# Finer pacing of the GpSimd embedding gathers against the one-hot table matmuls

A Trainium2 kernel in raw Bass, reviewed for correctness before it was run.

## The reference

~~~python
import numpy as np
import jax
import jax.numpy as jnp
def _softmax(x, axis=-1):
    return jax.nn.softmax(x, axis=axis)
def _gelu(x):
    return jax.nn.gelu(x, approximate=True)
def _silu(x):
    return jax.nn.silu(x)
def _sigmoid(x):
    return jax.nn.sigmoid(x)
def _layernorm(x, axis=-1, eps=1e-05):
    m = jnp.mean(x, axis=axis, keepdims=True)
    v = jnp.var(x, axis=axis, keepdims=True)
    return (x - m) / jnp.sqrt(v + eps)
def _scatter_add(tgt, idx, src, axis=0):
    return tgt.at[idx].add(src)
def _segment_sum(src, seg, n):
    return jax.ops.segment_sum(src, seg, n)
kernel_name = 'mk_dlrm_tower_d1_rec_r8_eea472'
def setup_inputs(seed: int=0):
    np.random.seed(seed)
    _w = jnp.asarray
    def _rec_inputs():
        import jax
        import jax.numpy as jnp
        _tk = jax.random.key(seed)
        ids = jnp.stack([jax.random.randint(jax.random.fold_in(_tk, 200 + f), (512,), 0, v, jnp.int32) for f, v in enumerate([125000, 1000, 1000, 1000, 1250, 1000, 12500, 1000, 12500, 1250, 1250, 1250, 12500, 12500, 12500, 12500, 1000, 1250, 1000, 1000, 1000, 12500, 1000, 12500, 1250, 1250])], axis=1)
        tbl_0 = 0.05 * jax.random.normal(jax.random.fold_in(_tk, 500 + 0), (125000, 128), jnp.float32)
        tbl_1 = 0.05 * jax.random.normal(jax.random.fold_in(_tk, 500 + 1), (1000, 128), jnp.float32)
        tbl_2 = 0.05 * jax.random.normal(jax.random.fold_in(_tk, 500 + 2), (1000, 128), jnp.float32)
        tbl_3 = 0.05 * jax.random.normal(jax.random.fold_in(_tk, 500 + 3), (1000, 128), jnp.float32)
        tbl_4 = 0.05 * jax.random.normal(jax.random.fold_in(_tk, 500 + 4), (1250, 128), jnp.float32)
        tbl_5 = 0.05 * jax.random.normal(jax.random.fold_in(_tk, 500 + 5), (1000, 128), jnp.float32)
        tbl_6 = 0.05 * jax.random.normal(jax.random.fold_in(_tk, 500 + 6), (12500, 128), jnp.float32)
        tbl_7 = 0.05 * jax.random.normal(jax.random.fold_in(_tk, 500 + 7), (1000, 128), jnp.float32)
        tbl_8 = 0.05 * jax.random.normal(jax.random.fold_in(_tk, 500 + 8), (12500, 128), jnp.float32)
        tbl_9 = 0.05 * jax.random.normal(jax.random.fold_in(_tk, 500 + 9), (1250, 128), jnp.float32)
        tbl_10 = 0.05 * jax.random.normal(jax.random.fold_in(_tk, 500 + 10), (1250, 128), jnp.float32)
        tbl_11 = 0.05 * jax.random.normal(jax.random.fold_in(_tk, 500 + 11), (1250, 128), jnp.float32)
        tbl_12 = 0.05 * jax.random.normal(jax.random.fold_in(_tk, 500 + 12), (12500, 128), jnp.float32)
        tbl_13 = 0.05 * jax.random.normal(jax.random.fold_in(_tk, 500 + 13), (12500, 128), jnp.float32)
        tbl_14 = 0.05 * jax.random.normal(jax.random.fold_in(_tk, 500 + 14), (12500, 128), jnp.float32)
        tbl_15 = 0.05 * jax.random.normal(jax.random.fold_in(_tk, 500 + 15), (12500, 128), jnp.float32)
        tbl_16 = 0.05 * jax.random.normal(jax.random.fold_in(_tk, 500 + 16), (1000, 128), jnp.float32)
        tbl_17 = 0.05 * jax.random.normal(jax.random.fold_in(_tk, 500 + 17), (1250, 128), jnp.float32)
        tbl_18 = 0.05 * jax.random.normal(jax.random.fold_in(_tk, 500 + 18), (1000, 128), jnp.float32)
        tbl_19 = 0.05 * jax.random.normal(jax.random.fold_in(_tk, 500 + 19), (1000, 128), jnp.float32)
        tbl_20 = 0.05 * jax.random.normal(jax.random.fold_in(_tk, 500 + 20), (1000, 128), jnp.float32)
        tbl_21 = 0.05 * jax.random.normal(jax.random.fold_in(_tk, 500 + 21), (12500, 128), jnp.float32)
        tbl_22 = 0.05 * jax.random.normal(jax.random.fold_in(_tk, 500 + 22), (1000, 128), jnp.float32)
        tbl_23 = 0.05 * jax.random.normal(jax.random.fold_in(_tk, 500 + 23), (12500, 128), jnp.float32)
        tbl_24 = 0.05 * jax.random.normal(jax.random.fold_in(_tk, 500 + 24), (1250, 128), jnp.float32)
        tbl_25 = 0.05 * jax.random.normal(jax.random.fold_in(_tk, 500 + 25), (1250, 128), jnp.float32)
        _rk = jax.random.fold_in(_tk, 7)
        r_bottom_output = -0.000520686 + 1.00062 * jax.random.normal(jax.random.fold_in(_rk, 101), (512, 128), jnp.float32)
        W_top1 = 0.0456912 * jax.random.normal(jax.random.fold_in(_tk, 801), (479, 512), jnp.float32)
        W_top2 = 0.0441942 * jax.random.normal(jax.random.fold_in(_tk, 802), (512, 256), jnp.float32)
        W_top3 = 0.0625 * jax.random.normal(jax.random.fold_in(_tk, 803), (256, 1), jnp.float32)
        b_top1 = jnp.zeros((512,), jnp.float32)
        b_top2 = jnp.zeros((256,), jnp.float32)
        return (r_bottom_output, ids, tbl_0, tbl_1, tbl_2, tbl_3, tbl_4, tbl_5, tbl_6, tbl_7, tbl_8, tbl_9, tbl_10, tbl_11, tbl_12, tbl_13, tbl_14, tbl_15, tbl_16, tbl_17, tbl_18, tbl_19, tbl_20, tbl_21, tbl_22, tbl_23, tbl_24, tbl_25, W_top1, b_top1, W_top2, b_top2, W_top3)
    r_bottom_output, ids, tbl_0, tbl_1, tbl_2, tbl_3, tbl_4, tbl_5, tbl_6, tbl_7, tbl_8, tbl_9, tbl_10, tbl_11, tbl_12, tbl_13, tbl_14, tbl_15, tbl_16, tbl_17, tbl_18, tbl_19, tbl_20, tbl_21, tbl_22, tbl_23, tbl_24, tbl_25, W_top1, b_top1, W_top2, b_top2, W_top3 = _rec_inputs()
    def _L0_rec_setup():
        import jax, jax.numpy as jnp
        import numpy as np
        NUM_FEATURES = 27
        _TRIU_I, _TRIU_J = np.triu_indices(NUM_FEATURES, k=1)
        key = jax.random.key(seed)
        k1, k2 = jax.random.split(key)
        bottom_output = jax.random.normal(k1, (2048, 128), dtype=jnp.float32)
        embeddings = jax.random.normal(k2, (2048, 26, 128), dtype=jnp.float32)
        return {'bottom_output': bottom_output, 'embeddings': embeddings}
    _L0_rec_all = _L0_rec_setup()
    _L0_rec_in = {k: v for k, v in _L0_rec_all.items() if k in ()}
    del _L0_rec_all
    return {'r_bottom_output': r_bottom_output, 'ids': ids, 'tbl_0': tbl_0, 'tbl_1': tbl_1, 'tbl_2': tbl_2, 'tbl_3': tbl_3, 'tbl_4': tbl_4, 'tbl_5': tbl_5, 'tbl_6': tbl_6, 'tbl_7': tbl_7, 'tbl_8': tbl_8, 'tbl_9': tbl_9, 'tbl_10': tbl_10, 'tbl_11': tbl_11, 'tbl_12': tbl_12, 'tbl_13': tbl_13, 'tbl_14': tbl_14, 'tbl_15': tbl_15, 'tbl_16': tbl_16, 'tbl_17': tbl_17, 'tbl_18': tbl_18, 'tbl_19': tbl_19, 'tbl_20': tbl_20, 'tbl_21': tbl_21, 'tbl_22': tbl_22, 'tbl_23': tbl_23, 'tbl_24': tbl_24, 'tbl_25': tbl_25, 'W_top1': W_top1, 'b_top1': b_top1, 'W_top2': W_top2, 'b_top2': b_top2, 'W_top3': W_top3}
def reference(r_bottom_output, ids, tbl_0, tbl_1, tbl_2, tbl_3, tbl_4, tbl_5, tbl_6, tbl_7, tbl_8, tbl_9, tbl_10, tbl_11, tbl_12, tbl_13, tbl_14, tbl_15, tbl_16, tbl_17, tbl_18, tbl_19, tbl_20, tbl_21, tbl_22, tbl_23, tbl_24, tbl_25, W_top1, b_top1, W_top2, b_top2, W_top3):
    import jax
    import jax.numpy as jnp
    def _L0_rec_ref(bottom_output, embeddings):
        import jax, jax.numpy as jnp
        import numpy as np
        NUM_FEATURES = 27
        _TRIU_I, _TRIU_J = np.triu_indices(NUM_FEATURES, k=1)
        all_emb = jnp.concatenate([bottom_output[:, None, :], embeddings], axis=1)
        gram = jnp.einsum('bfd,bgd->bfg', all_emb, all_emb)
        return gram[:, _TRIU_I, _TRIU_J]
    e = jnp.stack([tbl_0[ids[:, 0]], tbl_1[ids[:, 1]], tbl_2[ids[:, 2]], tbl_3[ids[:, 3]], tbl_4[ids[:, 4]], tbl_5[ids[:, 5]], tbl_6[ids[:, 6]], tbl_7[ids[:, 7]], tbl_8[ids[:, 8]], tbl_9[ids[:, 9]], tbl_10[ids[:, 10]], tbl_11[ids[:, 11]], tbl_12[ids[:, 12]], tbl_13[ids[:, 13]], tbl_14[ids[:, 14]], tbl_15[ids[:, 15]], tbl_16[ids[:, 16]], tbl_17[ids[:, 17]], tbl_18[ids[:, 18]], tbl_19[ids[:, 19]], tbl_20[ids[:, 20]], tbl_21[ids[:, 21]], tbl_22[ids[:, 22]], tbl_23[ids[:, 23]], tbl_24[ids[:, 24]], tbl_25[ids[:, 25]]], axis=1)
    z = _L0_rec_ref(r_bottom_output, e)
    z = z.reshape(z.shape[0], -1)
    h = jnp.concatenate([z, r_bottom_output], axis=1)
    h = jnp.maximum(h @ W_top1 + b_top1, 0.0)
    h = jnp.maximum(h @ W_top2 + b_top2, 0.0)
    y = h @ W_top3
    return y
_drawn_inputs = setup_inputs
def setup_inputs(seed=0):
    import zlib
    import numpy as np
    out = dict(_drawn_inputs(seed))
    spreads = {'b_top1': (0.0, 0.1), 'b_top2': (0.0, 0.1)}
    factors = {}
    for name, (base, spread) in spreads.items():
        noise = np.random.default_rng([zlib.crc32(name.encode()), seed]).standard_normal(out[name].shape)
        drawn = base * np.exp(spread * noise) if base else spread * noise
        out[name] = jnp.asarray(drawn.astype(out[name].dtype))
    for name, factor in factors.items():
        out[name] = (out[name] * factor).astype(out[name].dtype)
    return out
~~~

## The kernel before

This version passed the check below.

~~~python
import concourse.bass as bass
from concourse import mybir
from contextlib import ExitStack
P = 128
B = 512
T = B // P
D = 128
NF = 27
FP = 32
NJ = 4
Q = P // NJ
HALF = NF // 2 + 1
NBLK = 3
H1, H2 = 512, 256
C1, C2 = H1 // P, H2 // P
ONEHOT = [1, 2, 3, 5, 7, 16, 18, 19, 20, 22, 24]
GATHER = [f for f in range(26) if f not in ONEHOT]
NO = len(ONEHOT)
NG = len(GATHER)
CUT = NBLK * 4
TURN_SLOTS = [*range(1, CUT), *range(HALF, HALF + NG + 1 - CUT)]
HOT_SLOTS = [CUT, CUT + 1, NF - 2, NF - 1, *range(HALF + NG + 1 - CUT, NF - 2)]
SLOTS = [0] + [None] * (NF - 1)
for _n, _s in enumerate(TURN_SLOTS):
    SLOTS[_s] = GATHER[_n] + 1
for _n, _s in enumerate(HOT_SLOTS):
    SLOTS[_s] = ONEHOT[_n] + 1
ROWS = [*range(NF), CUT, CUT + 1, NF - 1, NF - 1, CUT + 1]
PAIR_ROWS = {0: [(CUT, 2, (0, 1)), (NF, 2, (0, 1)), (NF + 4, 1, (1,))], 1: [(NF - 2, 2, (0, 1)), (NF + 2, 2, (1, 1))]}
COPIES = {1: (0, 0), 2: (0, 1), 3: (1, 0), 4: (0, 2), 6: (1, 1)}
OP = 125
ORS = [8] * 10 + [10]
OR = max(ORS)
HALF_OF = [r // 2 for r in ORS]
BEFORE = [sum(ORS[:i]) for i in range(NO + 1)]
NPAIRS = (NO + 1) // 2
TB = 4
_cuts = [0, TB, 2 * TB, CUT - 1, NG - 1, NG]
BATCHES = list(zip(_cuts[:-1], _cuts[1:]))
NBT = len(BATCHES)
PACE = {4 + 3 * n: ("hot", n) for n in range(1, NO + 1)}
PACE.update({42: ("gram", 1), 43: ("gram", 2), 45: ("gram", 3), 47: ("gram", 4), 49: ("l1", 1), 51: ("l1", 2),
             53: ("l2", 1), 54: ("gram", 5), 56: ("l1", 3), 58: ("l1", 4)})
NBANK = 2
NTBL = 3
NPAIR = 3
WARM = 20
GH = 16
NH = Q // GH
GB = GH // 2
GW = HALF
def steps():
    hot = [("hot", i) for i in range(NO)]
    turn = [[("turn", t, n) for n in range(NBT)] for t in range(T)]
    gram = [[("gram", t, h) for h in range(NH)] for t in range(T)]
    l1 = [[("l1", t, g) for g in range(2)] for t in range(T)]
    l2 = [[("l2", t, m) for m in range(C2)] for t in range(T)]
    merge, l3 = ([(layer, t) for t in range(T)] for layer in ("merge", "l3"))
    early = turn[0] + turn[1][:4]
    out = hot[:2]
    for n, x in enumerate(hot[2:]):
        out += early[n:n + 1] + [x]
    out += early[NO - 2:] + turn[1][4:]
    out += [turn[2][0], *gram[0], merge[0], gram[1][0], turn[2][1], turn[2][2], gram[1][1], merge[1]]
    out += [l1[0][0], turn[2][3], l1[0][1], turn[2][4], ("bottom", 1), *l2[0], gram[2][0], l3[0]]
    out += [l1[1][0], turn[3][0], l1[1][1], gram[2][1], merge[2], turn[3][1], *l2[1], turn[3][2], ("bottom", 2), l3[1]]
    out += [l1[2][0], turn[3][3], l1[2][1], turn[3][4], ("bottom", 3)]
    return out + [*gram[3], merge[3], ("rest", T - 1), *l2[2], ("last", T - 1), l3[2], *l2[3], l3[3]]
STEPS = steps()
L1_ENDS = [("l1", t, 1) for t in range(T - 1)] + [("last", T - 1)]
TURNS = [x for x in STEPS if x[0] == "turn"]
HOT_END = STEPS.index(("hot", NO - 1))
TAKERS = ["act" if STEPS.index(x) < HOT_END or x[2] != 3 else "dve" for x in TURNS]
def column(s, row):
    if row < NF:
        c = s if s < row < s + HALF else s + HALF
        return c if c != row else None
    if row < NF + 3:
        return s if ROWS[row] == NF - 1 else s + HALF
    if s == 0:
        return CUT
    return CUT + 1 if s == 1 and ROWS[row] == NF - 1 else None
def pair_place():
    places = []
    for a in range(4):
        for b in range(NBLK):
            for row in range(FP):
                c = column(4 * b + a, row)
                if c is not None:
                    i, j = sorted((SLOTS[ROWS[row]], SLOTS[c]))
                    places.append((FP * a + row, b, i * NF - i * (i + 1) // 2 + j - i - 1))
    return places
def tower(nc, bottom, ids, ids_t, tbls, hot_tbls, w1p, w1b, w2, small, out):
    fp32, fp32r, bf16, i32 = (mybir.dt.float32, mybir.dt.float32r, mybir.dt.bfloat16, mybir.dt.int32)
    ALU = mybir.AluOpType
    ACT = mybir.ActivationFunctionType
    ctx = ExitStack()
    with ctx:
        def sb(name, shape, dt=fp32):
            return ctx.enter_context(nc.sbuf_tensor(name, shape, dt))
        def ps(name, shape):
            return ctx.enter_context(nc.psum_tensor(name, shape, fp32))
        def sem(name):
            return ctx.enter_context(nc.semaphore(name))
        ident = sb("ident", [P, P])
        ids_sb = sb("ids_sb", [P, T, 26], i32)
        emb = sb("emb", [P, 2, NG, D])
        bot_sb = sb("bot_sb", [P, T, P])
        embT = sb("embT", [P, T, Q, NJ, FP])
        z_sb = sb("z_sb", [P, 2, 2, NBLK + 1, NJ, Q])
        place_i = sb("place_i", [P, NBLK + 1, NJ, Q], i32)
        far = sb("far", [P, NBLK, NJ, Q])
        row_no = sb("row_no", [P, NJ, Q])
        main_row = sb("main_row", [P, 1])
        other = sb("other", [P, NBLK, NJ, Q], i32)
        corner = sb("corner", [P, NJ, Q], i32)
        w1p_sb = sb("w1p_sb", [P, NBLK, H1])
        w1b_sb = sb("w1b_sb", [P, H1])
        w2_sb = sb("w2_sb", [P, C1, H2])
        small_sb = sb("small_sb", [P, C1 + 2 * C2])
        b1_sb = small_sb[:, 0:C1]
        b2_sb = small_sb[:, C1:C1 + C2]
        w3_sb = small_sb[:, C1 + C2:]
        h1_sb = sb("h1_sb", [P, C1, P])
        h2_sb = sb("h2_sb", [P, C2, P])
        y_sb = sb("y_sb", [1, B])
        warm_sb = sb("warm_sb", [P, B], bf16)
        row_i = sb("row_i", [P, 2, OR], i32)
        row_f = sb("row_f", [P, 2, OR])
        tbl_sb = sb("tbl_sb", [P, NTBL, OR, D])
        upper_sb = sb("upper_sb", [P, 2, OR, D], fp32r)
        lower_sb = sb("lower_sb", [P, 2, OR, D], fp32r)
        ids_bc = sb("ids_bc", [P, NTBL, 2, B], i32)
        hot = sb("hot", [P, 2, OR, B], fp32r)
        turn_ps = [ps(f"turn_ps{i}", [P, TB * P]) for i in range(NBANK)]
        gram_ps = [ps(f"gram_ps{h}", [P, 2, B]) for h in range(NH)]
        mlp_ps = ps("mlp_ps", [P, 2, B])
        pair_ps = [*gram_ps, mlp_ps]
        h1_pair = [mlp_ps[:, c // 2, c % 2 * P:(c % 2 + 1) * P] for c in range(C1)]
        h1_last = [mlp_ps[:, 0, 0:P], turn_ps[0][:, 0:P], turn_ps[1][:, 0:P], gram_ps[0][:, 0, 0:P]]
        h2_pair = [mlp_ps[:, 1, m * P:(m + 1) * P] for m in range(C2)]
        h2_last = [mlp_ps[:, m, 0:P] for m in range(C2)]
        y_ps = mlp_ps[0:1, 1, 3 * P:4 * P]
        ids_in = sem("ids_in")
        bottom_in = sem("bottom_in")
        bottom_out = sem("bottom_out")
        w1_in, w2_in, small_in = sem("w1_in"), sem("w2_in"), sem("small_in")
        tbl_in = [sem(f"tbl_in{i}") for i in range(NTBL)]
        first_in = sem("first_in")
        idbc_in = [sem(f"idbc_in{i}") for i in range(NTBL)]
        gathered = [[sem(f"gathered{t}_{n}") for n in range(NBT)] for t in range(T)]
        const_set = sem("const_set")
        ident_zero = sem("ident_zero")
        place_set = sem("place_set")
        row_ready = sem("row_ready")
        less_ready = sem("less_ready")
        upper_ready = sem("upper_ready")
        lower_ready = sem("lower_ready")
        hot_ready = sem("hot_ready")
        warm_ready = sem("warm_ready")
        place_ready = sem("place_ready")
        other_ready = sem("other_ready")
        merged = sem("merged")
        z_rest_ready = sem("z_rest_ready")
        z0_ready = sem("z0_ready")
        turn_done = sem("turn_done")
        hot_done = sem("hot_done")
        hot_out = [sem(f"hot_out{n}") for n in range(NPAIR)]
        turn_out = {"act": sem("turn_out_act"), "dve": sem("turn_out_dve")}
        gram_done = sem("gram_done")
        gram_out = {"act": sem("gram_out_act"), "dve": sem("gram_out_dve")}
        l1_done, l2_done, l3_done = sem("l1_done"), sem("l2_done"), sem("l3_done")
        h1_ready = {"act": sem("h1_act"), "dve": sem("h1_dve")}
        h2_ready = sem("h2_ready")
        y_out = sem("y_out")
        stored = sem("stored")
        block = ctx.enter_context(nc.Block())
        def wait_copied(eng, bank, whole=True):
            n = len(range(bank, NPAIRS, NPAIR))
            eng.wait_ge(hot_out[bank], n + (whole and (NPAIRS - 1) % NPAIR == bank))
        def wait_turned(eng, u):
            e = TAKERS[u]
            eng.wait_ge(turn_out[e], sum(TAKERS[v] == e for v in range(u + 1)))
        def wait_features(eng, t):
            last = TURNS.index(("turn", t, NBT - 1))
            for e in ("act", "dve"):
                n = sum(TAKERS[v] == e for v in range(last + 1))
                if n:
                    eng.wait_ge(turn_out[e], n)
            if t == 0:
                for bank in range(NPAIR):
                    wait_copied(eng, bank, whole=False)
                eng.wait_ge(bottom_out, 1)
        def take_turn(eng, copy, x):
            u = TURNS.index(x)
            s0, s1 = BATCHES[x[2]]
            eng.wait_ge(turn_done, u + 1)
            src = turn_ps[u % NBANK][:, 0:(s1 - s0) * P].rearrange("p (s j q) -> p j q s", s=s1 - s0, j=NJ)
            first = TURN_SLOTS[s0]
            dst = embT[:, x[1], :, :, first:first + s1 - s0].rearrange("p q j s -> p j q s")
            copy(dst, src).then_inc(turn_out[TAKERS[u]], 1)
        def take_gram(eng, copy, t, h, quadrants, who):
            eng.wait_ge(gram_done, t * NH + h + 1)
            if h == 0 and t >= 2:
                eng.wait_ge(l1_done, 2 * (t - 1))
            for j in quadrants:
                for a in range(4):
                    nb = NBLK + (a < 2)
                    own = gram_ps[h][FP * j:FP * (j + 1), :, j % 2 * 2 * GW + a:]
                    own = bass.AP(own.tensor, own.offset, [own.ap[0], [GW, 2], [4, nb], [B, 2], [4 * GW, GB]])
                    dst = z_sb[FP * a:FP * (a + 1), t % 2, :, 0:nb, j, h * GH:(h + 1) * GH]
                    last = copy(dst.rearrange("p w b (k q) -> p w b k q", k=2), own)
            last.then_inc(gram_out[who], 1)
        def merge(dve, t):
            for e in ("act", "dve"):
                dve.wait_ge(gram_out[e], NH * (t + 1))
            part = z_sb[:, t % 2]
            nc.vector.copy_predicated(part[:, 0, 1:NBLK], other[:, 1:NBLK], part[:, 1, 1:NBLK])\
                .then_inc(z_rest_ready, 1)
            nc.vector.copy_predicated(part[:, 0, 0], other[:, 0], part[:, 1, 0]).then_inc(merged, 1)
            dve.wait_ge(merged, t + 1)
            nc.vector.copy_predicated(part[0:2 * FP, 0, 0], corner[0:2 * FP], part[0:2 * FP, 0, NBLK])\
                .then_inc(z0_ready, 1)
        def place_masks(dve):
            dve.wait_ge(place_set, 1)
            for a in range(4):
                quad = slice(FP * a, FP * (a + 1))
                nc.vector.tensor_scalar(far[quad], place_i[quad, 0:NBLK], float(-FP * a - a - HALF // 2), None,
                                        ALU.add).then_inc(place_ready, 1)
                nc.vector.tensor_scalar(row_no[quad], place_i[quad, 0], float(-FP * a), None, ALU.add)\
                    .then_inc(place_ready, 1)
            dve.wait_ge(place_ready, 8)
            nc.vector.tensor_tensor(far[:], far[:], far[:], ALU.mult).then_inc(place_ready, 1)
            nc.vector.tensor_scalar(main_row[:], row_no[:, 0, 0:1], NF + 1.5, None, ALU.is_lt).then_inc(place_ready, 1)
            nc.vector.tensor_scalar(corner[:], row_no[:], NF + 2.5, None, ALU.is_gt)
            dve.wait_ge(place_ready, 10)
            nc.vector.tensor_scalar(other[:], far[:], float((HALF // 2 - 1) ** 2) + 0.5, main_row[:, 0:1],
                                    ALU.is_gt, ALU.mult).then_inc(other_ready, 1)
            dve.wait_ge(other_ready, 1)
        def relu(eng, who, out, src, bias):
            if who == "act":
                return nc.scalar.activation(out, src, ACT.Relu, bias=bias)
            return nc.vector.tensor_scalar(out, src, bias, 0.0, ALU.add, ALU.max)
        def h1_place(t):
            return h1_pair if t < T - 1 else h1_last
        def h1_taker(t, c):
            return ("act", "dve")[c // 2 if t < T - 1 else c % 2]
        def layer1_out(eng, who, t):
            if t == 0:
                eng.wait_ge(small_in, 16)
            for c in range(C1):
                if h1_taker(t, c) == who:
                    eng.wait_ge(l1_done, 2 * t + (c // 2 if t < T - 1 else c) + 1)
                    relu(eng, who, h1_sb[:, c, :], h1_place(t)[c], b1_sb[:, c:c + 1]).then_inc(h1_ready[who], 1)
        def layer2_out(eng, who, t):
            place = h2_pair if t < T - 1 else h2_last
            for m in range(C2):
                if who == ("act" if t < T - 1 or m == 0 else "dve"):
                    eng.wait_ge(l2_done, t + 1 if t < T - 1 else t + m + 1)
                    relu(eng, who, h2_sb[:, m, :], place[m], b2_sb[:, m:m + 1]).then_inc(h2_ready, 1)
        @block.sync
        def _(sp):
            def load_rows(a, r0, r1, table, landed):
                sp.dma_start(tbl_sb[:, a, r0:r1, :], table[:, r0:r1, :]).then_inc(landed, 16)
            def load_table(i):
                a = i % NTBL
                if i >= NTBL:
                    sp.wait_ge(lower_ready, 2 * (i - NTBL + 1))
                n = P if i < 2 else OP
                if i > 0:
                    sp.dma_start(ids_bc[0:n, a, 0, :], ids_t[i:i + 1, :].to_broadcast([n, B])).then_inc(idbc_in[a], 16)
                table = hot_tbls[:, BEFORE[i]:BEFORE[i + 1], :]
                if i == 0:
                    load_rows(a, 0, HALF_OF[0], table, first_in)
                    load_rows(a, HALF_OF[0], ORS[0], table, tbl_in[a])
                else:
                    load_rows(a, 0, ORS[i], table, tbl_in[a])
            sp.dma_start(ids_sb[:], ids.rearrange("(p t) f -> p t f", p=P)).then_inc(ids_in, 16)
            load_table(0)
            load_table(1)
            for i in range(2, 5):
                load_table(i)
            sp.dma_start(bot_sb[:], bottom.rearrange("d (t n) -> d t n", t=T)).then_inc(bottom_in, 16)
            for i in range(5, NO):
                load_table(i)
            sp.dma_start(w1p_sb[:], w1p).then_inc(w1_in, 16)
            sp.dma_start(w1b_sb[:], w1b).then_inc(w1_in, 16)
            sp.dma_start(w2_sb[:], w2.rearrange("(k p) n -> p k n", p=P)).then_inc(w2_in, 16)
            sp.dma_start(small_sb[:], small).then_inc(small_in, 16)
            sp.wait_ge(y_out, T)
            sp.dma_start(out.rearrange("b o -> o b"), y_sb[:]).then_inc(stored, 16)
            sp.wait_ge(stored, 16)
        @block.gpsimd
        def _(pool):
            pool.memset(ident[:], 0.0).then_inc(ident_zero, 1)
            pool.iota(row_i[:, 0], pattern=[[1, OR]], base=0, channel_multiplier=ORS[0]).then_inc(const_set, 1)
            pool.iota(row_i[:, 1], pattern=[[1, OR]], base=0, channel_multiplier=OR).then_inc(const_set, 1)
            pool.iota(place_i[:], pattern=[[-4, NBLK + 1], [0, NJ], [0, Q]], base=0,
                      channel_multiplier=1).then_inc(place_set, 1)
            pool.wait_ge(ident_zero, 1)
            pool.affine_select(out=ident[:], in_=ident[:], compare_op=ALU.not_equal, fill=1.0, base=0,
                               pattern=[[-1, P]], channel_multiplier=1).then_inc(const_set, 1)
            pool.wait_ge(ids_in, 16)
            for t in range(T):
                for n, (s0, s1) in enumerate(BATCHES):
                    if t >= 2:
                        pool.wait_ge(turn_done, TURNS.index(("turn", t - 2, n)) + 1)
                    for s in range(s0, s1):
                        f = GATHER[s]
                        if t * NG + s in PACE:
                            stage, n_done = PACE[t * NG + s]
                            pool.wait_ge({"hot": hot_done, "gram": gram_done, "l1": l1_done, "l2": l2_done}[stage],
                                         n_done)
                        pool.indirect_dma_start(emb[:, t % 2, s, :], None, tbls[f],
                                                bass.IndirectOffsetOnAxis(ids_sb[:, t, f:f + 1], 0))\
                            .then_inc(gathered[t][n], 16)
        @block.scalar
        def _(act):
            act.dma_start(ids_bc[:, 0, 0, :], ids_t[0:1, :].to_broadcast([P, B])).then_inc(idbc_in[0], 16)
            def less_one(i):
                a = i % NTBL
                act.wait_ge(idbc_in[a], 16 * (i // NTBL + 1))
                if i >= NTBL:
                    act.wait_ge(hot_ready, BEFORE[i - NTBL + 1])
                nc.scalar.activation(ids_bc[0:OP, a, 1, :], ids_bc[0:OP, a, 0, :], ACT.Copy, bias=-1.0)\
                    .then_inc(less_ready, 1)
            def upper_part(i):
                b, a = i % 2, i % NTBL
                if i >= 2:
                    act.wait_ge(hot_done, i - 1)
                    act.wait_ge(lower_ready, 2 * (i - 1))
                n = HALF_OF[i]
                for r in (0, n):
                    if i == 0 and r == 0:
                        act.wait_ge(first_in, 16)
                    else:
                        act.wait_ge(tbl_in[a], 16 * (i // NTBL + 1))
                    nc.scalar.copy(upper_sb[0:OP, b, r:r + n], tbl_sb[0:OP, a, r:r + n])\
                        .then_inc(upper_ready, 1)
            def pair_out(k, part):
                act.wait_ge(hot_done, min(2 * k + 2, NO))
                pair = pair_ps[k % NPAIR]
                own = [(HOT_SLOTS[2 * k], 2, (0, 1)) if 2 * k + 1 < NO else (HOT_SLOTS[2 * k], 1, (0,))]
                rows = PAIR_ROWS.get(k, own)
                row, n, of = rows[part]
                for tiles in ([slice(0, T)] if k < NPAIRS - 1 else [slice(0, 1), slice(1, T)]):
                    nt = tiles.stop - tiles.start
                    if n == 1 or of[0] == of[1]:
                        src = pair[:, of[0]:of[0] + 1].to_broadcast([P, n, B]) if n > 1 else pair[:, of[0]:of[0] + 1]
                    else:
                        src = pair[:]
                    last = nc.scalar.copy(
                        embT[:, tiles, :, :, row:row + n].rearrange("p t q j s -> p t j q s"),
                        src[:, :, tiles.start * P:tiles.stop * P].rearrange("p s (t j q) -> p t j q s", t=nt, j=NJ))
                    if part == len(rows) - 1:
                        last.then_inc(hot_out[k % NPAIR], 1)
            less_one(0)
            upper_part(0)
            less_one(1)
            for x in STEPS:
                if x[0] == "hot" and x[1] + 1 < NO:
                    upper_part(x[1] + 1)
                if x[0] == "hot":
                    i = x[1]
                    if i + 2 < NO:
                        less_one(i + 2)
                    if i in COPIES:
                        pair_out(*COPIES[i])
                    elif i % 2 == 1 or i == NO - 1:
                        pair_out(i // 2, 0)
                    if i == 8:
                        act.wait_ge(bottom_in, 16)
                        nc.scalar.copy(embT[:, :, :, :, 0].rearrange("p t q j -> p t j q"),
                                       bot_sb[:].rearrange("p t (j q) -> p t j q", j=NJ)).then_inc(bottom_out, 1)
                elif x[0] == "turn" and TAKERS[TURNS.index(x)] == "act":
                    take_turn(act, nc.scalar.copy, x)
                elif x[0] == "gram":
                    take_gram(act, nc.scalar.copy, x[1], x[2], (2, 3), "act")
                elif x in L1_ENDS:
                    layer1_out(act, "act", x[1])
                elif x[0] == "l2" and x[2] == C2 - 1:
                    layer2_out(act, "act", x[1])
                elif x[0] == "l3":
                    t = x[1]
                    act.wait_ge(l3_done, t + 1)
                    nc.scalar.copy(y_sb[:].rearrange("o (p t) -> o p t", t=T)[:, :, t], y_ps).then_inc(y_out, 1)
        @block.vector
        def _(dve):
            nc.vector.memset(warm_sb[:], 0.0).then_inc(warm_ready, 1)
            dve.wait_ge(const_set, 2)
            nc.vector.tensor_copy(row_f[:], row_i[:]).then_inc(row_ready, 1)
            dve.wait_ge(row_ready, 1)
            for i in range(NO):
                b, a = i % 2, i % NTBL
                dve.wait_ge(idbc_in[a], 16 * (i // NTBL + 1))
                if i >= 2:
                    dve.wait_ge(hot_done, i - 1)
                rows = row_f[:, int(ORS[i] == OR)]
                single = HALF_OF[0] if i == 0 else 0
                for r in range(single):
                    nc.vector.tensor_scalar(hot[0:OP, b, r, :], ids_bc[0:OP, a, 0, :], rows[0:OP, r:r + 1],
                                            None, ALU.is_equal).then_inc(hot_ready, 1)
                dve.wait_ge(less_ready, i + 1)
                for r in range(single, ORS[i], 2):
                    nc.vector.tensor_scalar(hot[0:OP, b, r:r + 2, :], ids_bc[0:OP, a, :, :], rows[0:OP, r:r + 1],
                                            None, ALU.is_equal).then_inc(hot_ready, 2)
                dve.wait_ge(upper_ready, 2 * (i + 1))
                step = HALF_OF[i] if i < 2 else ORS[i]
                for r in range(0, ORS[i], step):
                    nc.vector.tensor_tensor(lower_sb[0:OP, b, r:r + step], tbl_sb[0:OP, a, r:r + step],
                                            upper_sb[0:OP, b, r:r + step].bitcast(fp32),
                                            ALU.subtract).then_inc(lower_ready, step // HALF_OF[i])
            place_masks(dve)
            for x in STEPS:
                if x[0] == "turn" and TAKERS[TURNS.index(x)] == "dve":
                    take_turn(dve, nc.vector.tensor_copy, x)
                elif x[0] == "gram":
                    t = x[1]
                    h = x[2]
                    take_gram(dve, nc.vector.tensor_copy, t, h, (0, 1), "dve")
                elif x[0] == "merge":
                    merge(dve, x[1])
                elif x in L1_ENDS:
                    layer1_out(dve, "dve", x[1])
                elif x[0] == "l2" and x[2] == C2 - 1:
                    layer2_out(dve, "dve", x[1])
        @block.tensor
        def _(pe):
            pe.wait_ge(warm_ready, 1)
            for _ in range(WARM):
                nc.tensor.matmul(turn_ps[0][:], warm_sb[:, 0:P], warm_sb[:], start=True, stop=True)
            def hot_table(i):
                b, bank = i % 2, pair_ps[i // 2 % NPAIR][:, i % 2]
                if i // 2 >= NPAIR:
                    pe.wait_ge(hot_out[i // 2 % NPAIR], i // 2 // NPAIR)
                n = HALF_OF[i]
                for r in range(ORS[i]):
                    if r % n == 0:
                        pe.wait_ge(upper_ready, 2 * i + r // n + 1)
                    pe.wait_ge(hot_ready, BEFORE[i] + r + 1)
                    nc.tensor.matmul(bank, upper_sb[0:OP, b, r, :], hot[0:OP, b, r, :],
                                     start=(r == 0), stop=False)
                for r in range(ORS[i]):
                    if r % n == 0:
                        pe.wait_ge(lower_ready, 2 * i + r // n + 1)
                    last = nc.tensor.matmul(bank, lower_sb[0:OP, b, r, :], hot[0:OP, b, r, :],
                                            start=False, stop=(r == ORS[i] - 1))
                last.then_inc(hot_done, 1)
            def transposes(t, n):
                s0, s1 = BATCHES[n]
                u = TURNS.index(("turn", t, n))
                if n == 0 and t == 0:
                    pe.wait_ge(const_set, 3)
                pe.wait_ge(gathered[t][n], 16 * (s1 - s0))
                if u >= NBANK:
                    wait_turned(pe, u - NBANK)
                for s in range(s0, s1):
                    last = nc.tensor.transpose(turn_ps[u % NBANK][:, (s - s0) * P:(s - s0 + 1) * P],
                                               emb[:, t % 2, s, :], ident[:])
                last.then_inc(turn_done, 1)
            def gram(t, h):
                if h == 0:
                    wait_features(pe, t)
                if t == 0 and h == 1:
                    wait_copied(pe, 1)
                if t == 1 and h == 0:
                    wait_copied(pe, (NPAIRS - 1) % NPAIR)
                if t > 0:
                    for who in ("act", "dve"):
                        pe.wait_ge(gram_out[who], (t - 1) * NH + h + 1)
                for q in range(GH):
                    for j in range(0, NJ, 2):
                        own = embT[:, t, h * GH + q, j:j + 2, :]
                        windows = bass.AP(own.tensor, own.offset, [own.ap[0], [FP, 2], [HALF, 2], [1, GW]])
                        out = gram_ps[h][FP * j:FP * (j + 2), q // GB, q % GB * 4 * GW:(q % GB + 1) * 4 * GW]
                        last = nc.tensor.matmul(out, own.rearrange("p j s -> p (j s)"), windows,
                                                start=True, stop=True)
                last.then_inc(gram_done, 1)
            def bottom(t, c):
                nc.tensor.matmul(h1_place(t)[c], w1b_sb[:, c * P:(c + 1) * P], bot_sb[:, t],
                                 start=True, stop=False)
            def first_bottom(t):
                if t == 0:
                    pe.wait_ge(w1_in, 32)
                    wait_copied(pe, 2)
                else:
                    pe.wait_ge(h1_ready["act"], 2 * t)
                bottom(t, 0)
            def layer1(t, g):
                if t == 0 and g == 0:
                    first_bottom(t)
                if t > 0 and g == 1:
                    pe.wait_ge(y_out, t)
                for c in (2 * g, 2 * g + 1):
                    if c > 0:
                        bottom(t, c)
                    else:
                        pe.wait_ge(z_rest_ready, t + 1)
                        pe.wait_ge(z0_ready, t + 1)
                    for b in (*range(1, NBLK), 0):
                        last = nc.tensor.matmul(h1_place(t)[c], w1p_sb[:, b, c * P:(c + 1) * P],
                                                z_sb[:, t % 2, 0, b, :, :].rearrange("p j q -> p (j q)"),
                                                start=False, stop=(b == 0))
                last.then_inc(l1_done, 1)
            def other_bottoms(t):
                for u in range(len(TURNS) - NBANK, len(TURNS)):
                    wait_turned(pe, u)
                for c in range(1, C1):
                    if c == C1 - 1:
                        for who in ("act", "dve"):
                            pe.wait_ge(gram_out[who], t * NH + 1)
                    bottom(t, c)
            def layer1_last(t):
                pe.wait_ge(z_rest_ready, T)
                for blocks in ((1, 2), (0,)):
                    if blocks == (0,):
                        pe.wait_ge(z0_ready, T)
                    for c in range(C1):
                        for b in blocks:
                            last = nc.tensor.matmul(h1_place(t)[c], w1p_sb[:, b, c * P:(c + 1) * P],
                                                    z_sb[:, t % 2, 0, b, :, :].rearrange("p j q -> p (j q)"),
                                                    start=False, stop=(b == 0))
                        if blocks == (0,):
                            last.then_inc(l1_done, 1)
            def layer2(t, m):
                if t == 0 and m == 0:
                    pe.wait_ge(w2_in, 16)
                place = h2_pair if t < T - 1 else h2_last
                if t < T - 1 and m == 0:
                    pe.wait_ge(h1_ready["dve"], 2 * t + 2)
                if t == T - 1 and m == 1:
                    pe.wait_ge(y_out, t)
                for c in range(C1):
                    if m == 0:
                        n = c % 2 if t < T - 1 else c // 2
                        pe.wait_ge(h1_ready[h1_taker(t, c)], 2 * t + n + 1)
                    last = nc.tensor.matmul(place[m], w2_sb[:, c, m * P:(m + 1) * P], h1_sb[:, c, :],
                                            start=(c == 0), stop=(c == C1 - 1))
                if t == T - 1 or m == C2 - 1:
                    last.then_inc(l2_done, 1)
            def layer3(t):
                pe.wait_ge(h2_ready, C2 * (t + 1))
                for m in range(C2):
                    last = nc.tensor.matmul(y_ps, w3_sb[:, m:m + 1], h2_sb[:, m, :],
                                            start=(m == 0), stop=(m == C2 - 1))
                last.then_inc(l3_done, 1)
            for x in STEPS:
                if x[0] == "hot":
                    hot_table(x[1])
                elif x[0] == "turn":
                    transposes(x[1], x[2])
                elif x[0] == "gram":
                    gram(x[1], x[2])
                elif x[0] == "l1":
                    layer1(x[1], x[2])
                elif x[0] == "bottom":
                    first_bottom(x[1])
                elif x[0] == "rest":
                    other_bottoms(x[1])
                elif x[0] == "last":
                    layer1_last(x[1])
                elif x[0] == "l2":
                    layer2(x[1], x[2])
                elif x[0] == "l3":
                    layer3(x[1])
def kernel(**inputs):
    import numpy as _np
    import concourse.bacc as _bacc
    from concourse import mybir as _mybir
    from concourse.bass_utils import run_bass_kernel_spmd as _run
    nc = _bacc.Bacc("TRN2", target_bir_lowering=False, num_devices=1)
    pairs = NF * (NF - 1) // 2
    w1 = _np.asarray(inputs["W_top1"])
    ids = _np.asarray(inputs["ids"])
    w1_pairs = _np.zeros((P, NBLK, H1), w1.dtype)
    for part, block, row in pair_place():
        w1_pairs[part, block] = w1[row]
    hot_tables = _np.zeros((P, BEFORE[NO], D), _np.asarray(inputs["tbl_1"]).dtype)
    for i, f in enumerate(ONEHOT):
        hot_tables[:OP, BEFORE[i]:BEFORE[i + 1]] = _np.asarray(inputs[f"tbl_{f}"]).reshape(OP, ORS[i], D)
    laid = {
        "bottom_t": _np.asarray(inputs["r_bottom_output"]).reshape(P, T, D).transpose(2, 1, 0).reshape(D, B),
        "ids": ids,
        "ids_t": ids[:, ONEHOT].T.reshape(NO, P, T).transpose(0, 2, 1).reshape(NO, B),
        **{f"tbl_{f}": inputs[f"tbl_{f}"] for f in GATHER},
        "hot_tables": hot_tables,
        "w1_pairs": w1_pairs,
        "w1_bottom": w1[pairs:],
        "W_top2": inputs["W_top2"],
        "small": _np.concatenate([_np.asarray(inputs[n]).reshape(-1, P).T for n in ("b_top1", "b_top2", "W_top3")], 1),
    }
    arrays, aps = {}, {}
    for name, a in laid.items():
        a = _np.ascontiguousarray(a)
        arrays[f"in_{name}_dram"] = a
        aps[name] = nc.dram_tensor(f"in_{name}_dram", a.shape, _mybir.dt.from_np(a.dtype),
                                   kind="ExternalInput").ap()
    out = nc.dram_tensor("out_0_dram", (B, 1), _mybir.dt.float32, kind="ExternalOutput").ap()
    tower(nc, aps["bottom_t"], aps["ids"], aps["ids_t"], {f: aps[f"tbl_{f}"] for f in GATHER}, aps["hot_tables"],
          aps["w1_pairs"], aps["w1_bottom"], aps["W_top2"], aps["small"], out)
    r = _run(nc, [arrays], core_ids=[0])
    return r.results[0]["out_0_dram"]
~~~

## The change

The gathers issued from GpSimd are paced by progress on the tensor engine so that they do not crowd out other traffic. The change makes the pace twice as fine during the one-hot phase. A new semaphore, `half_done`, counts the end of each table's upper-part matmuls and the end of its lower-part matmuls, and `PACE` releases gathers on half tables. The later pacing points on `gram`, `l1` and `l2` each move one gather earlier, except `("gram", 2)`, which stays at 43.

~~~diff
--- before.py
+++ after.py
@@ -37,11 +37,11 @@
 TB = 4
 _cuts = [0, TB, 2 * TB, CUT - 1, NG - 1, NG]
 BATCHES = list(zip(_cuts[:-1], _cuts[1:]))
 NBT = len(BATCHES)
-PACE = {4 + 3 * n: ("hot", n) for n in range(1, NO + 1)}
-PACE.update({42: ("gram", 1), 43: ("gram", 2), 45: ("gram", 3), 47: ("gram", 4), 49: ("l1", 1), 51: ("l1", 2),
-             53: ("l2", 1), 54: ("gram", 5), 56: ("l1", 3), 58: ("l1", 4)})
+PACE = {5 + 3 * n // 2: ("half", n) for n in range(1, 2 * NO)}
+PACE.update({41: ("gram", 1), 43: ("gram", 2), 44: ("gram", 3), 46: ("gram", 4), 48: ("l1", 1), 50: ("l1", 2),
+             52: ("l2", 1), 53: ("gram", 5), 55: ("l1", 3), 57: ("l1", 4)})
 NBANK = 2
 NTBL = 3
 NPAIR = 3
 WARM = 20
@@ -164,8 +164,9 @@
         z_rest_ready = sem("z_rest_ready")
         z0_ready = sem("z0_ready")
         turn_done = sem("turn_done")
         hot_done = sem("hot_done")
+        half_done = sem("half_done")
         hot_out = [sem(f"hot_out{n}") for n in range(NPAIR)]
         turn_out = {"act": sem("turn_out_act"), "dve": sem("turn_out_dve")}
         gram_done = sem("gram_done")
         gram_out = {"act": sem("gram_out_act"), "dve": sem("gram_out_dve")}
@@ -308,9 +309,9 @@
                     for s in range(s0, s1):
                         f = GATHER[s]
                         if t * NG + s in PACE:
                             stage, n_done = PACE[t * NG + s]
-                            pool.wait_ge({"hot": hot_done, "gram": gram_done, "l1": l1_done, "l2": l2_done}[stage],
+                            pool.wait_ge({"half": half_done, "gram": gram_done, "l1": l1_done, "l2": l2_done}[stage],
                                          n_done)
                         pool.indirect_dma_start(emb[:, t % 2, s, :], None, tbls[f],
                                                 bass.IndirectOffsetOnAxis(ids_sb[:, t, f:f + 1], 0))\
                             .then_inc(gathered[t][n], 16)
@@ -437,16 +438,18 @@
                 for r in range(ORS[i]):
                     if r % n == 0:
                         pe.wait_ge(upper_ready, 2 * i + r // n + 1)
                     pe.wait_ge(hot_ready, BEFORE[i] + r + 1)
-                    nc.tensor.matmul(bank, upper_sb[0:OP, b, r, :], hot[0:OP, b, r, :],
-                                     start=(r == 0), stop=False)
+                    last = nc.tensor.matmul(bank, upper_sb[0:OP, b, r, :], hot[0:OP, b, r, :],
+                                            start=(r == 0), stop=False)
+                last.then_inc(half_done, 1)
                 for r in range(ORS[i]):
                     if r % n == 0:
                         pe.wait_ge(lower_ready, 2 * i + r // n + 1)
                     last = nc.tensor.matmul(bank, lower_sb[0:OP, b, r, :], hot[0:OP, b, r, :],
                                             start=False, stop=(r == ORS[i] - 1))
                 last.then_inc(hot_done, 1)
+                nc.tensor.nop().then_inc(half_done, 1)
             def transposes(t, n):
                 s0, s1 = BATCHES[n]
                 u = TURNS.index(("turn", t, n))
                 if n == 0 and t == 0:
~~~

## The check

The check is the build for the chip, then a run in the instruction-level simulator with its race detector on. The run must end, and the outputs must be finite and agree with the reference within bounds. The ways it can end:

A. it passes
B. a data race: two accesses to the same memory (SBUF, PSUM or DRAM) that nothing orders, a PSUM bank conflict among them
C. a semaphore race: a wait that different increments can meet, or an increment or clear that is not ordered with a wait and can change what the wait sees
D. deadlock or hang: instructions wait on each other for ever, whether the build finds the cycle, the simulator stops, or the run times out
E. NaN or inf turns up in an output or on the way
F. wrong values: finite, but they differ from the reference by more than the check allows
G. a read of memory that was never written or still holds another tile's data, or an access out of bounds
H. the build refuses the kernel: no space, an operand or instruction that the hardware rules do not allow, or a check of the builder such as low-precision accumulation
I. the chip stops the program with an error

## The review, before the run

**New semaphore `half_done`, producers.** It has two kinds of increment per table.
- The last upper matmul carries `last.then_inc(half_done, 1)`, which fires when that matmul completes on the array.
- The end of the table is marked by `nc.tensor.nop().then_inc(half_done, 1)`, because the last lower matmul already carries `hot_done`.

These two are not the same class of instruction. The Trainium skill ("PSUM — Partial Sum Buffer") says a nop runs on the sequencer. It waits only for earlier instructions to be dispatched, so its increment is no completion signal.

Call the matmul increment of table i M_i and the nop increment N_i. For table 0, the 8 upper and 8 lower matmuls fit in the 64-deep queue given by the Trainium skill ("TensorE: Matmul & The Clock Gate"). The lower matmuls wait on `lower_ready`. VectorE raises that after `upper_ready`, and it depends on no upper matmul of the same table. Nothing therefore makes N_0 follow M_0.

**Consumer.** GpSimd runs `pool.wait_ge(..., n_done)` with n = 1 to 21. `wait_ge(half_done, 1)` at gather 6 can be met by M_0 or by N_0. Likewise n = 21 at gather 36 is meant for M_10 but can be met by N_10 while M_10 is in flight. No wait separates each pair, and the counter is shared, so the count does not say which event happened. Elsewhere the kernel splits semaphores by producer (`turn_out`, `gram_out` and `h1_ready` each have act and dve versions). `h2_ready`, which does mix engines on the last tile, is waited on only at the full count `C2 * (t + 1)`. The `half_done` waits are at partial counts.

**Does data depend on it?** No. The gathers write `emb[:, t % 2, s, :]`. Reuse for t >= 2 is guarded by `pool.wait_ge(turn_done, ...)`, and the transposes wait for `gathered[t][n]`. An early release would change only timing, so a data race or wrong values are unlikely.

**Deadlock.** NG = 15 and the batches are 0–4, 4–8, 8–11, 11–14 and 14–15. `5 + 3 * n // 2` gives keys 6, 8, 9, 11, 12, 14, ... 36, all distinct and below 41.

| Step on PE | Gathers | Largest pace needed | Available before it |
|---|---|---|---|
| turn (0,1) | 4–7 | 1 half | 6 |
| turn (0,2) | 8–10 | 3 halves | 8 |
| turn (0,3) | 11–13 | 5 halves | 10 |
| turn (1,0) | 15–18 | 9 halves | 14 |
| turn (1,3) | 26–28 | 15 halves | 20 |
| turn (2,0) | 30–33 | 19 halves | 22 |
| turn (2,3) | 41–43 | gram 2 | gram 4 |
| turn (2,4) | 44 | gram 3 | gram 4 |
| turn (3,0) | 45–48 | gram 4, l1 1 | gram 5, l1 3 |
| turn (3,1) | 49–52 | l1 2, l2 1 | l1 4, l2 1 |
| turn (3,2) | 53–55 | gram 5, l1 3 | gram 6, l1 4 |
| turn (3,3) | 56–58 | l1 4 | l1 4 or more |

No gather waits on PE work that follows its own transpose. The total of 22 increments covers the largest wait of 21.

**Checked and safe.**
- `hot_done` still rises once per table on the last lower matmul, so reuse of `upper_sb`, `hot` and the pair banks is ordered as before.
- The accumulation flags `start=(r == 0)` and `stop=(r == ORS[i] - 1)` are unchanged.
- `last` is bound in both loops, since every `ORS[i]` is at least 8.
- No shape, dtype, address or allocation changes beyond one semaphore.
- The dictionary passed to `wait_ge` no longer has "hot", and no `PACE` entry still uses that key.

**Least trusted place.** It is the nop's increment on the same semaphore as the matmul's. The remaining doubt is whether the detector orders a tensor nop behind earlier matmuls. If it treats the nop as in-order engine work, nothing else here fails.

Chances: A 29%, B 3%, C 61%, D 2%, E 0.5%, F 1%, G 0.5%, H 2%, I 1%.

Forecast: C.

## The result

The version failed with a semaphore race.

~~~text
SemaphoreRace: Pool (I-122) waits for semaphore $149 half_done >= 1, which can be met by PE (I-873) (incremented it to 1) and also by PE (I-884) (incremented it to 2): on hardware the wait may pass after either.
~~~

## The repair

A later version passed the same check. Against the failing version:

~~~diff
--- before.py
+++ after.py
@@ -38,7 +38,7 @@
 _cuts = [0, TB, 2 * TB, CUT - 1, NG - 1, NG]
 BATCHES = list(zip(_cuts[:-1], _cuts[1:]))
 NBT = len(BATCHES)
-PACE = {5 + 3 * n // 2: ("half", n) for n in range(1, 2 * NO)}
+PACE = {4 + 3 * n // 2: ("half" if n % 2 else "hot", (n + 1) // 2) for n in range(1, 2 * NO)}
 PACE.update({41: ("gram", 1), 43: ("gram", 2), 44: ("gram", 3), 46: ("gram", 4), 48: ("l1", 1), 50: ("l1", 2),
              52: ("l2", 1), 53: ("gram", 5), 55: ("l1", 3), 57: ("l1", 4)})
 NBANK = 2
@@ -310,7 +310,7 @@
                         f = GATHER[s]
                         if t * NG + s in PACE:
                             stage, n_done = PACE[t * NG + s]
-                            pool.wait_ge({"half": half_done, "gram": gram_done, "l1": l1_done, "l2": l2_done}[stage],
+                            pool.wait_ge({"half": half_done, "hot": hot_done, "gram": gram_done, "l1": l1_done, "l2": l2_done}[stage],
                                          n_done)
                         pool.indirect_dma_start(emb[:, t % 2, s, :], None, tbls[f],
                                                 bass.IndirectOffsetOnAxis(ids_sb[:, t, f:f + 1], 0))\
@@ -448,7 +448,6 @@
                     last = nc.tensor.matmul(bank, lower_sb[0:OP, b, r, :], hot[0:OP, b, r, :],
                                             start=False, stop=(r == ORS[i] - 1))
                 last.then_inc(hot_done, 1)
-                nc.tensor.nop().then_inc(half_done, 1)
             def transposes(t, n):
                 s0, s1 = BATCHES[n]
                 u = TURNS.index(("turn", t, n))
~~~

## Which parts matter

Each of these was run through the same check:

- only the part of the repair at lines 313 to 313 (from `pool.wait_ge({"half": half_done, "gram": gram_done, "l1": l1_done, "l2`) of the failing version: failed with a semaphore race, as before
- only the part of the repair at lines 451 to 451 (from `nc.tensor.nop().then_inc(half_done, 1)`) of the failing version: deadlocked ("DeadlockException: Deadlock detected! / simulate(): machine quiescent with 6 timeline(s) still parked — deadlock: /   core 0 I-1078: parked on SemWait { wait: SyncWait { sync_type: semaphore, id: 118, ant_name: Some("gathered1_0"), wait_mode: sem_ge_imm, wait_value: Some(64), wait_reg: None }, receive_overhead_ns: 12 }")
- the repair without its part at lines 41 to 41 (from `PACE = {5 + 3 * n // 2: ("half", n) for n in range(1, 2 * NO)}`) of the failing version: deadlocked ("DeadlockException: Deadlock detected! / simulate(): machine quiescent with 6 timeline(s) still parked — deadlock: /   core 0 I-1078: parked on SemWait { wait: SyncWait { sync_type: semaphore, id: 118, ant_name: Some("gathered1_0"), wait_mode: sem_ge_imm, wait_value: Some(64), wait_reg: None }, receive_overhead_ns: 12 }")
- the repair without its part at lines 451 to 451 (from `nc.tensor.nop().then_inc(half_done, 1)`) of the failing version: failed with a semaphore race, as before

## Why

**The fault.** The version raises one semaphore, `half_done`, from two kinds of PE instruction. The last upper-part matmul of each table carries `last.then_inc(half_done, 1)`. The end of the table carries `nc.tensor.nop().then_inc(half_done, 1)`.

A matmul's increment fires when the matmul completes. The Trainium skill ("PSUM — Partial Sum Buffer") states that a nop runs on the sequencer, which waits only until earlier instructions are dispatched, so its increment does not signal completion. Nothing in `hot_table` orders the nop's increment after the matmul's. The `lower_ready` waits between them depend on VectorE and on no upper matmul of the same table.

**The message.** The wait `half_done >= 1` occurs once. `5 + 3 * n // 2` with n = 1 gives gather 6, in the t = 0 trip.

Table 0 has `ORS[0]` = 8 and `HALF_OF[0]` = 4. After its last upper matmul come two `lower_ready` waits, eight lower matmuls and the nop. If each of these takes one number, the nop is eleven after the matmul, which is the distance from I-873 to I-884. So I-873 is the matmul that should bring the count to 1. I-884 is the nop that should bring it to 2, and it can also be the one that meets the wait.

**What removes it.** Deleting the nop line is the part of the repair that removes the race. The repair without that deletion still failed with a semaphore race. Afterwards `half_done` is raised only by matmuls, which the Trainium skill ("TensorE: Matmul & The Clock Gate") says complete in program order. The count then names one event. `hot_done`, also raised only by matmuls, passed in the version before the change. The repair thus removes the ambiguity and does more than quiet the report.

**Why the deletion is not enough.** Deleting the nop alone deadlocked. `half_done` then rises once per table, to 11, while `PACE` still waits for values up to 21.

On PE, hot tables 0 to 6 come before `("turn", 1, 0)`, and hot table 7 comes after it. On Pool, gathers 15 to 18 fill `gathered[1][0]`, and the entries at 15, 17 and 18 need 7, 8 and 9. Gather 15 passes with 7. Gather 17 waits for 8, which hot table 7 must supply. PE waits at the transposes of (1, 0) for 64 on `gathered1_0`, which gathers 17 and 18 must complete. Neither can move. The tool names that wait.

**The other lines.** The new `PACE` takes odd n from `half_done` and even n from `hot_done`, each at `(n + 1) // 2`. This fits one increment per table on each semaphore, and the even entries are again `4 + 3 * m` for `("hot", m)`, as before the change, though m now stops at 10 where it went to 11. Without this line the repair deadlocked with the same message. That program has the same waits as the nop-only one, because the extra dictionary key goes unused.

Line 313 alone changed nothing. It gives the new `PACE` its "hot" key, and the repair without it was not run.

**Not settled.** The repair also moves the half-table entries one gather earlier (4 in place of 5), and that offset was not run separately. It moves release times and leaves the producers of the semaphores alone. The tool does not state the rule by which it left the nop unordered; the skill page gives a reason on the hardware, not the tool's rule. Later waits on `half_done` have the same form, but only the first is reported.

## On a chip

The skill's PSUM page says a tensor nop's increment can fire while an earlier matmul is still running, so the ambiguous wait could occur on a chip. By the code, the harm would be limited to gathers released early, because `turn_done` guards reuse of `emb` and `gathered` guards its reading. No chip run is shown.

## The review in hindsight

The review was right in cause and letter. The deciding step was to separate the two producers: "These two are not the same class of instruction." It then checked that the `lower_ready` waits between them do not depend on the same table's upper matmuls, and that the waits sit at partial counts. It worked out `half_done, 1` at gather 6, the wait the tool reported.

It also kept the semaphore's ambiguity apart from data safety, which kept it away from B and F. Its deadlock table, with two half-steps per table, showed no hang in this version. The deadlocks in the partial repairs come only when the nop is gone and the old counts stay.

It kept a stated doubt about how the detector treats a tensor nop, reflected in 29% for a pass. The code alone could not close that doubt, and the runs did. No real flaw appears.

## What to carry to other kernels

When a change adds a second producer to a counted semaphore, and a wait at a partial count takes one of two increments and not the other, check that the two are ordered, even on the same engine. A trailing nop on the tensor queue does not by itself signal that earlier matmuls have finished; put the increment on the matmul or on a drain. A separate semaphore for the nop would end the ambiguity of the count, but would still not signal that the matmuls have finished. When an increment is removed, recount every wait on that semaphore, because here removing the nop without rescaling `PACE` turned the race into a deadlock.
